# A change to a kernel

A Trainium2 kernel in raw Bass. Each change is traced through the code before it is run; then its result is given, and at the end why.

## The inputs

The reference program's inputs, by name, type and shape:

~~~text
L0_attn_x: float32 [8, 512, 128]
L0_attn_W_in: float32 [4, 128, 776]
L0_attn_conv_w: float32 [4, 512, 4]
L0_attn_conv_b: float32 [4, 512]
L0_attn_dt_bias: float32 [4, 8]
L0_attn_A_log: float32 [4, 8]
L0_attn_D: float32 [4, 8]
L0_attn_gate_norm_w: float32 [4, 256]
L0_attn_W_out: float32 [4, 256, 128]
L0_attn_block_norm_w: float32 [4, 128]
L0_attn_final_norm_w: float32 [128]
L0_ffn_norm_weight: float32 [128]
L0_ffn_router_w: float32 [8, 128]
L0_ffn_sw1: float32 [128, 512]
L0_ffn_sb1: float32 [512]
L0_ffn_sw2: float32 [512, 128]
L0_ffn_sb2: float32 [128]
L0_ffn_ew1: float32 [8, 128, 512]
L0_ffn_eb1: float32 [8, 512]
L0_ffn_ew2: float32 [8, 512, 128]
L0_ffn_eb2: float32 [8, 128]
L0_c: float32 [8, 128]
L0_wmod: float32 [128, 768]
~~~

## The kernel

This version passes the check below. Parts that the changes do not touch are left out, as marked.

~~~python
import concourse.bass as bass
from concourse import mybir
from contextlib import ExitStack
F32 = mybir.dt.float32
BF16 = mybir.dt.bfloat16
F32R = mybir.dt.float32r
ACT = mybir.ActivationFunctionType
ALU = mybir.AluOpType
AX = mybir.AxisListType
P = 128
NB, L, DM = 8, 512, 128
NL, DI, NH, HD, DS = 4, 256, 8, 32, 128
CH = 128
NC = L // CH
NE, HE = 8, 512
STEPS = NL * NB
EXPLN = "natural_log_exp_and_others"
C_WDT, C_BNW, C_CW, C_CB, C_DTB, C_NA, C_D, C_GW = 0, 32, 33, 49, 53, 54, 55, 57
NPAR = 60
NX = NE + 1
HT = HE // P
F_B1, F_B2, F_NW, F_FW, F_RW = 0, NX * HT, NX * HT + NX, NX * HT + NX + 1, NX * HT + NX + 2
NPAR2 = F_RW + NE
K_ID, K_ONE, K_MASK, K_SEL, K_SELX = 0, 128, 256, 768, 1792
K_SELD, K_M1, K_M2, K_EPS5, K_EPS8, K_TRI = 2048, 2080, 2081, 2082, 2083, 2084
NCST = K_TRI + 64
W_COL = [DI, DI + P, 2 * DI, 2 * DI + DS, 0, P]
SILU_TURN = [2, 3, 0, 1, 4, 5]
X0, X1, TB, TC = 0, 1, 2, 3
def wait(eng, sem, value):
    if isinstance(value, int) and value <= 0:
        return
    eng.wait_ge(sem, value)
def build(nc, x, w_in, w_out, par, cst, c_t, wmod, par2, w1, w2, out):
    ctx = ExitStack()
    with ctx:
        scope = [ctx]
        def sb(name, cols, dt=F32, parts=P):
            return scope[0].enter_context(nc.sbuf_tensor(name, [parts, cols], dt))
        def sem(name):
            return ctx.enter_context(nc.semaphore(name))
        bank = [ctx.enter_context(nc.psum_tensor(f"bank{i}", [P, 512], F32)) for i in range(8)]
        h = sb("h", NB * L)
        xT = sb("xT", NB * L)
        PAR = sb("PAR", NL * NPAR)
        CST = sb("CST", NCST)
        MOD = sb("MOD", 48)
# ... lines 48 to 55 left out
        ones_row = sb("ones_row", P)
        PAR2 = sb("PAR2", NPAR2)
        RAW = [sb(f"RAW{w}", NX * HE) for w in range(2)]
        scope[0] = ExitStack()
        WA = [sb(f"WA{t}", P) for t in range(6)]
        WDT = sb("WDT", 32)
        WO_raw, WO = sb("WO_raw", 2 * DM), sb("WO", 2 * DM)
        sqh, lnm, rB, hn = sb("sqh", L), sb("lnm", L), sb("rB", L), sb("hn", L)
        cv = [sb(f"cv{t}", L) for t in range(4)]
# ... lines 65 to 75 left out
        E = [sb(f"E{g}", 512) for g in range(2)]
        M = [sb(f"M{g}", 512) for g in range(2)]
        S = [None] + [sb(f"S{c}", DI) for c in range(1, NC)]
# ... lines 79 to 87 left out
        xn = sb("xn", 2 * L)
        cT, cS, wm = sb("cT", NB), sb("cS", NB), sb("wm", 6 * DM)
        gsg = sb("gsg", 16)
        scope[0].close()
        scope[0] = ctx
        WH = [sb(f"WH{w}", NX * HE, F32R) for w in range(2)]
        WL = [sb(f"WL{w}", NX * HE, F32R) for w in range(2)]
        nH, nL = sb("nH", 2 * L, F32R), sb("nL", 2 * L, F32R)
        hr = [RAW[0][:, t * L:(t + 1) * L] for t in range(HT)]
        hH = [sb(f"hH{t}", L, F32R) for t in range(HT)]
        hL = [sb(f"hL{t}", L, F32R) for t in range(HT)]
        sqf, lnf, rf, nT = sb("sqf", L), sb("lnf", L), sb("rf", L), sb("nT", L)
        pr, prx, rnk, pm, cmb, cr = [sb(n, 32) for n in ("pr", "prx", "rnk", "pm", "cmb", "cr")]
        cgt, ceq = sb("cgt", 256), sb("ceq", 256)
        csum = sb("csum", 4)
        C3 = sb("C3", P, BF16)
        CT = sb("CT", L, BF16, parts=32)
        eb, ec, acc, fo, ob = [RAW[1][:, t * L:(t + 1) * L] for t in range(5)]
        gaf = sb("gaf", NB)
        s_cst, s_x, s_par, s_mod = sem("cst_in"), sem("x_in"), sem("par_in"), sem("mod_in")
        const_v, const_p = sem("const_v"), sem("const_p")
        bn_v, rstd_a, xn_v, xt_mm, xt_ev = sem("bn_v"), sem("rstd_a"), sem("xn_v"), sem("xt_mm"), sem("xt_ev")
        cs_a, mod_mm, mod_v = sem("cs_a"), sem("mod_mm"), sem("mod_v")
        wa = [sem(f"wa{t}") for t in range(6)]
        s_wo, p4_in = sem("wo_in"), sem("p4_in")
        wdt_a, hup, sqh_a, ms_mm, rb_a, hn_v = sem("wdt_a"), sem("hup"), sem("sqh_a"), sem("ms_mm"), sem("rb_a"), sem("hn_v")
        dt_mm, pj_mm, tap_v, silu_a, dtc_v, dta_a, tr_mm = sem("dt_mm"), sem("pj_mm"), sem("tap_v"), sem("silu_a"), sem("dtc_v"), sem("dta_a"), sem("tr_mm")
        g_mm, t_mm, t_ev, d_mm, e_a, m_v, y_mm = sem("g_mm"), sem("t_mm"), sem("t_ev"), sem("d_mm"), sem("e_a"), sem("m_v"), sem("y_mm")
        px_p, st_mm, s_v, e2_mm, e2_a, yi_mm = sem("px_p"), sem("st_mm"), sem("s_v"), sem("e2_mm"), sem("e2_a"), sem("yi_mm")
        dx_v, fin_v, fin_p, wos_a = sem("dx_v"), sem("fin_v"), sem("fin_p"), sem("wos_a")
        sq_a, ss_mm, ry_a, out_mm, o_v = sem("sq_a"), sem("ss_mm"), sem("ry_a"), sem("out_mm"), sem("o_v")
        s_ffw, s_out = sem("ffw_in"), sem("out_done")
        wh_a, wl_v, c3_v = sem("wh_a"), sem("wl_v"), sem("c3_v")
        pa, pv, pm_mm = sem("prep_a"), sem("prep_v"), sem("prep_mm")
        u_mm, r_a, r_v, hi_a, lo_v, dn_mm = sem("u_mm"), sem("r_a"), sem("r_v"), sem("hi_a"), sem("lo_v"), sem("dn_mm")
        cb_mm, eo_a, ec_v, acc_p, fo_v, ft_mm, ob_a = [sem(n) for n in ("cb_mm", "eo_a", "ec_v", "acc_p", "fo_v", "ft_mm", "ob_a")]
        def steps(eng, body):
            body(0, A=True, B=False, C=False, N=True)
            body(1, A=True, B=True, C=False, N=True)
            body(2, A=True, B=True, C=True, N=True)
            with eng.Fori(3, STEPS - 1) as k:
                body(k, A=True, B=True, C=True, N=True)
            body(STEPS - 1, A=True, B=True, C=True, N=False)
            body(STEPS, A=False, B=True, C=True, N=False)
            body(STEPS + 1, A=False, B=False, C=True, N=False)
        def blocks(eng, body):
            body(0, prep=True)
            with eng.Fori(1, NB - 1) as b:
                body(b, prep=True)
            body(NB - 1, prep=False)
        block = ctx.enter_context(nc.Block())
        @block.sync
        def _(sp):
            sp.dma_start(CST[:, :], cst).then_inc(s_cst, 16)
            for q in range(4):
                sp.dma_start(xin[:, q * 1024:(q + 1) * 1024].rearrange("p (n d) -> p n d", d=DM),
                             x[q * 1024:(q + 1) * 1024, :].rearrange("(n p) d -> p n d", p=P)).then_inc(s_x, 16)
            sp.dma_start(cT[:, :], c_t).then_inc(s_mod, 16)
            sp.dma_start(wm[:, :], wmod).then_inc(s_mod, 16)
            sp.dma_start(PAR[:, :], par).then_inc(s_par, 16)
            for t in range(6):
                sp.dma_start(WA[t][:, :], w_in[0, :, W_COL[t]:W_COL[t] + P]).then_inc(wa[t], 16)
            sp.dma_start(PAR2[:, :], par2).then_inc(s_ffw, 16)
            for w, src in enumerate((w1, w2)):
                sp.dma_start(RAW[w][:, :], src).then_inc(s_ffw, 16)
            def body(k, A, B, C, N):
                if B:
                    j = k - 1
                    lj = sp.snap(j // NB)
                    wait(sp, wos_a, 2 * j)
                    sp.wait_ge(s_par, 16)
                    sp.dma_start(WO_raw[:, :].rearrange("p (t n) -> p t n", t=2),
                                 w_out[lj, :, :].rearrange("(t p) n -> p t n", p=P)).then_inc(s_wo, 16)
                if N:
                    ln = sp.snap((k + 1) // NB)
                for t in range(6):
                    if N:
                        wait(sp, pj_mm, 6 * k + t + 1)
                        sp.wait_ge(s_par, 16)
                        sp.dma_start(WA[t][:, :], w_in[ln, :, W_COL[t]:W_COL[t] + P]).then_inc(wa[t], 16)
                if A:
                    wait(sp, dtc_v, 11 * k + 9)
                    wait(sp, e2_mm, 2 * k)
                    for c in range(NC):
                        sp.dma_start(P4[:, c * CH:(c + 1) * CH], p2[32 * c:32 * c + 32, :]).then_inc(p4_in, 16)
            steps(sp, body)
            def store(b):
                sp.wait_ge(ob_a, b + 1)
                sp.wait_ge(s_ffw, 48)
                sp.dma_start(out[bass.ds(b * L, L), :].rearrange("(s p) d -> p s d", p=P),
                             ob.rearrange("p (s d) -> p s d", s=4)).then_inc(s_out, 16)
            store(0)
            with sp.Fori(1, NB) as b:
                store(b)
            sp.wait_ge(s_out, 16 * NB)
        @block.tensor
        def _(pe):
            mm = nc.tensor.matmul
            pe.wait_ge(cs_a, 1)
            pe.wait_ge(s_mod, 32)
            for i in range(6):
                ins = mm(bank[4][:, 8 * i:8 * i + 8], wm[:, i * DM:(i + 1) * DM], cS[:, :], start=True, stop=True)
            ins.then_inc(mod_mm, 1)
            pe.wait_ge(s_cst, 16)
            def turn_input(b):
                for half, free in enumerate((hup, xt_ev)):
                    wait(pe, xn_v, 3 * b + 2 + half)
                    wait(pe, free, b)
                    for n in range(4):
                        ins = nc.tensor.transpose(bank[half][:, n * P:(n + 1) * P],
                                                  xn[:, half * L + n * P:half * L + (n + 1) * P], ident)
                    ins.then_inc(xt_mm, 1)
            turn_input(0)
            with pe.Fori(1, NB) as b:
                turn_input(b)
            def body(k, A, B, C, N):
                j, i2 = k - 1, k - 2
                if A:
                    wait(pe, hn_v, k + 1)
                    wait(pe, wdt_a, k + 1)
                    wait(pe, dta_a, 6 * k)
                    for c in range(NC):
                        ins = mm(bank[4][32 * c:32 * c + 32, 0:CH], WDT[:, :], hn[:, c * CH:(c + 1) * CH],
                                 start=True, stop=True, tile_position=(0, 32 * c))
                    ins.then_inc(dt_mm, 1)
                def project(t):
                    wait(pe, wa[t], 16 * (k + 1))
                    if t < 2:
                        wait(pe, silu_a, 6 * k - 1 + t)
                    else:
                        wait(pe, tap_v, 16 * k + 4 * (t - 1))
                    mm(bank[t % 2][:, :], WA[t][:, :], hn[:, :], start=True, stop=True).then_inc(pj_mm, 1)
                if A:
                    project(0)
                    project(1)
                if C:
# ... lines 224 to 226 left out
                    mm(bank[3][:, :], mean256[:, :], sqy[1][:, :], start=False, stop=True).then_inc(ss_mm, 1)
                    wait(pe, wos_a, 2 * (i2 + 1))
                    mm(bank[2][:, :], WO[:, 0:DM], y2[0][:, :], start=True, stop=False)
                    mm(bank[2][:, :], WO[:, DM:2 * DM], y2[1][:, :], start=False, stop=True).then_inc(out_mm, 1)
                def turn(c):
                    if c == 0:
                        wait(pe, silu_a, 6 * j + 4)
                        if A:
                            wait(pe, dtc_v, 11 * k + 1)
                        else:
                            wait(pe, dta_a, 6 * k)
# ... lines 238 to 242 left out
                    dst = bank[4 if c % 2 == 0 else 3]
                    for n, t in enumerate((X0, X1, TB)):
                        ins = nc.tensor.transpose(dst[:, n * P:(n + 1) * P], xbc[t][:, c * CH:(c + 1) * CH], ident)
                    ins.then_inc(t_mm, 1)
# ... lines 247 to 266 left out
                def within(c):
                    wait(pe, m_v, 8 * j + 2 * c + 2)
                    wait(pe, px_p, 7 * j + 2 * c + 1)
                    if c == 0:
                        wait(pe, fin_v, 4 * j - 1)
                    for hh in range(NH):
                        q = 32 * (hh % 4)
                        ins = mm(bank[6 + hh // 4][q:q + 32, c * CH:(c + 1) * CH], dtx[c][:, hh * HD:(hh + 1) * HD],
                                 M[hh // 4][:, (hh % 4) * CH:(hh % 4 + 1) * CH], start=True, stop=True,
                                 tile_position=(0, q))
                    ins.then_inc(y_mm, 1)
# ... lines 278 to 312 left out
                if B:
                    wait(pe, m_v, 8 * j + 8)
                    mm(bank[5][:, 128:512], selxb[0:32, 0:P], P4[:, 128:512], start=True, stop=True).then_inc(e2_mm, 1)
                    wait(pe, s_v, 5 * j + 5)
                    for t in range(2):
# ... lines 318 to 322 left out
                if A:
                    wait(pe, dtc_v, 11 * k + 10)
                    if B:
                        wait(pe, s_v, 5 * j + 5)
                    nc.tensor.transpose(bank[4][:, 0:P], dt_[:, :], ident)
                    nc.tensor.transpose(bank[4][:, P:2 * P], wdec[:, :], ident).then_inc(tr_mm, 1)
                if B:
                    wait(pe, e2_a, 2 * j + 1)
                    mm(bank[5][:, 128:512], selxb[0:32, P:2 * P], P4[:, 128:512], start=True, stop=True).then_inc(e2_mm, 1)
                if A:
                    wait(pe, dta_a, 6 * k + 5)
                    wait(pe, dtc_v, 11 * k + 11)
                    mm(bank[4][:, 256:288], onesb[:, :], spend[:, :], start=True, stop=True).then_inc(tr_mm, 1)
                if N:
# ... lines 337 to 346 left out
            def square_mean(n):
                wait(pe, pa, 11 * n + 1)
                wait(pe, pv, 25 * n)
                mm(bank[7][:, :], mean128[:, :], sqf[:, :], start=True, stop=True).then_inc(pm_mm, 1)
            def mean(n):
                wait(pe, pv, 25 * n + 2)
                wait(pe, pa, 11 * n + 2)
                mm(bank[7][:, :], mean128[:, :], xT[:, bass.ds(n * L, L)], start=True, stop=True).then_inc(pm_mm, 1)
            def variance(n):
                wait(pe, pa, 11 * n + 4)
                mm(bank[7][:, :], mean128[:, :], sqf[:, :], start=True, stop=True).then_inc(pm_mm, 1)
            def square_mean_2(n):
                wait(pe, pa, 11 * n + 7)
                mm(bank[7][:, :], mean128[:, :], sqf[:, :], start=True, stop=True).then_inc(pm_mm, 1)
            def logits(n):
                wait(pe, pv, 25 * n + 6)
                for c in range(4):
                    ins = mm(bank[7][:, 8 * c:8 * c + 8], nT[:, c * P:(c + 1) * P], PAR2[:, F_RW:F_RW + NE],
                             start=True, stop=True)
                ins.then_inc(pm_mm, 1)
            def turn_weights(n):
                wait(pe, pv, 25 * n + 24)
                for c in range(4):
                    ins = nc.tensor.transpose(bank[7][:, :].bitcast(BF16)[0:32, c * P:(c + 1) * P],
                                              C3[:, 32 * c:32 * c + 32], idb[:, :])
                ins.then_inc(pm_mm, 1)
            NEXT = {4: square_mean, 11: mean, 16: variance, 24: square_mean_2, 29: logits}
            OWN = {2: turn_weights}
            def body_ff(b, prep):
                first = isinstance(b, int) and b == 0
                for e in range(NX):
# ... lines 378 to 383 left out
                            wait(pe, pa, 11 * b + 10)
                        if first and t == 0:
                            wait(pe, wl_v, 2 * e + 1)
                        if t < HT - 1:
                            wait(pe, r_a, 3 * q - 2 + t)
                        else:
                            wait(pe, r_v, q)
                        w = slice(e * HE + t * P, e * HE + (t + 1) * P)
                        nh = nH[:, bass.ds((b % 2) * L, L)]
                        nl = nL[:, bass.ds((b % 2) * L, L)]
                        mm(bank[t][:, :], WH[0][:, w], nh, start=True, stop=False)
                        mm(bank[t][:, :], WH[0][:, w], nl, start=False, stop=False)
                        mm(bank[t][:, :], WL[0][:, w], nh, start=False, stop=True).then_inc(u_mm, 1)
                        if down:
                            down_product(q - 1, ep, t, first)
                        if prep and HT * e + t in NEXT:
                            NEXT[HT * e + t](b + 1)
                        if HT * e + t in OWN:
                            OWN[HT * e + t](b)
                    if down and ep > 0:
                        wait(pe, ec_v, b * NE - 1 if e == 0 else b * NE + ep - 1)
                        if ep == 1:
                            wait(pe, pv, 25 * b + 25)
                            wait(pe, ob_a, b)
                        mm(bank[6][:, :], selb[0:32, (ep - 1) * P:ep * P], CT[:, :],
                           start=True, stop=True).then_inc(cb_mm, 1)
                    if e == 1 and not first:
                        turn_out(b - 1)
            def down_product(q, e, t, first):
                if t == 0:
                    wait(pe, eo_a, q if e == 0 else q - 1)
                    if first:
                        wait(pe, wl_v, 2 * e + 2)
                wait(pe, lo_v, HT * q + t + 1)
                wait(pe, hi_a, HT * q + t + 1)
                w = slice(e * HE + t * P, e * HE + (t + 1) * P)
                dst = bank[4 + e % 2]
                mm(dst[:, :], WH[1][:, w], hH[t][:, :], start=(t == 0), stop=False)
                mm(dst[:, :], WH[1][:, w], hL[t][:, :], start=False, stop=False)
                mm(dst[:, :], WL[1][:, w], hH[t][:, :], start=False, stop=(t == HT - 1)).then_inc(dn_mm, 1)
            def turn_out(b):
                wait(pe, fo_v, b + 1)
                wait(pe, ec_v, NE * (b + 1))
                for c in range(4):
                    ins = nc.tensor.transpose(bank[6][:, c * P:(c + 1) * P], fo[:, c * P:(c + 1) * P], ident)
                ins.then_inc(ft_mm, 1)
            for piece in NEXT.values():
                piece(0)
            blocks(pe, body_ff)
            for t in range(HT):
                down_product(NB * NX - 1, NX - 1, t, False)
            wait(pe, ec_v, NB * NE - 1)
            mm(bank[6][:, :], selb[0:32, (NE - 1) * P:NE * P], CT[:, :],
               start=True, stop=True).then_inc(cb_mm, 1)
            turn_out(NB - 1)
        @block.scalar
        def _(act):
            f = nc.scalar.activation
            act.wait_ge(s_mod, 32)
            f(cS[:, :], cT[:, :], ACT.Silu).then_inc(cs_a, 1)
            nc.scalar.preload_act_table_set(EXPLN)
            act.wait_ge(s_par, 16)
            act.wait_ge(s_cst, 16)
            na = PAR[:, :].rearrange("p (l n) -> p l n", n=NPAR)[:, :, C_NA]
            f(na, na, ACT.Exp).then_inc(rstd_a, 1)
            act.wait_ge(bn_v, 64)
            f(lnv[:, :], mv[:, :].rearrange("p (n two) -> p n two", two=2)[:, :, 1], ACT.Ln, bias=eps5).then_inc(rstd_a, 1)
            act.wait_ge(rstd_a, 2)
            f(rstd[:, :], lnv[:, :], ACT.Exp, scale=-0.5).then_inc(rstd_a, 1)
            act.wait_ge(mod_v, 6)
            with act.Fori(0, NB) as b:
                hb = act.snap(b * L)
                act.wait_ge(xt_mm, 2 * b + 1)
                f(h[:, bass.ds(hb, L)], bank[0][:, :], ACT.Identity, scale=MOD[:, bass.ds(b + 8, 1)],
                  bias=MOD[:, bass.ds(b, 1)]).then_inc(hup, 1)
                act.wait_ge(xt_mm, 2 * b + 2)
                f(xT[:, bass.ds(hb, L)], bank[1][:, :], ACT.Copy).then_inc(xt_ev, 1)
            def norm_square(n):
                wait(act, dt_mm, n)
                f(WDT[:, :], PAR[:, bass.ds(n // NB * NPAR + C_WDT, 32)], ACT.Copy).then_inc(wdt_a, 1)
                wait(act, hup, n + 1)
                wait(act, ms_mm, n)
                f(sqh[:, :], h[:, bass.ds(n % NB * L, L)], ACT.Square).then_inc(sqh_a, 1)
            def norm_root(n):
                wait(act, ms_mm, n + 1)
                wait(act, hn_v, n)
                f(lnm[:, :], bank[5][:, :], ACT.Ln, bias=eps5).then_inc(rb_a, 1)
                wait(act, rb_a, 2 * n + 1)
                f(rB[:, :], lnm[:, :], ACT.Exp, scale=-0.5).then_inc(rb_a, 1)
            def body(k, A, B, C, N):
                j, i2 = k - 1, k - 2
                if C:
                    for t in range(2):
# ... lines 477 to 486 left out
                if A:
                    wait(act, dtc_v, 11 * k + 1)
                    f(ax[:, :], u[:, :], ACT.Abs).then_inc(dta_a, 1)
                    wait(act, dta_a, 6 * k + 1)
# ... lines 491 to 493 left out
                def decay_exp(i):
                    wait(act, d_mm, 8 * j + i + 1)
                    wait(act, m_v, 8 * j + i - 1)
                    f(E[i % 2][:, :], bank[2 + i % 2][:, :], ACT.Exp).then_inc(e_a, 1)
# ... lines 498 to 506 left out
                if A:
                    wait(act, dtc_v, 11 * k + 4)
                    f(ecs[:, :], cum[:, :], ACT.Exp, scale=-1.0, bias=cum[:, CH - 1:CH]).then_inc(dta_a, 1)
                if B:
                    for i in range(4, 6):
                        decay_exp(i)
                    wait(act, s_wo, 16 * (j + 1))
                    wait(act, out_mm, j)
                    gw = act.snap(j // NB * NPAR + C_GW)
                    for t in range(2):
                        f(WO[:, t * DM:(t + 1) * DM], WO_raw[:, t * DM:(t + 1) * DM], ACT.Copy,
                          scale=PAR[:, bass.ds(gw + t, 1)]).then_inc(wos_a, 1)
                    for i in range(6, 8):
                        decay_exp(i)
                if N:
                    norm_square(k + 1)
                if B:
                    wait(act, e2_mm, 2 * j + 1)
                    wait(act, fin_v, 4 * j)
                    f(E2[0][:, :], bank[5][:, 128:512], ACT.Exp).then_inc(e2_a, 1)
# ... lines 527 to 530 left out
                if B:
                    wait(act, e2_mm, 2 * j + 2)
                    f(E2[1][:, :], bank[5][:, 128:512], ACT.Exp).then_inc(e2_a, 1)
                if A:
# ... lines 535 to 539 left out
                if A:
                    for turn, t in enumerate((TB, TC, X0, X1)):
                        wait(act, tap_v, 16 * k + 4 * (t + 1))
                        if t == TB:
# ... lines 544 to 549 left out
                    for t in range(2):
                        wait(act, pj_mm, 6 * k + 5 + t)
                        wait(act, fin_p, 4 * (k - 1))
                        f(zs[:, bass.ds((k % 2) * 2 * L + t * L, L)], bank[t][:, :], ACT.Silu).then_inc(silu_a, 1)
            norm_square(0)
            norm_root(0)
            steps(act, body)
            act.wait_ge(s_ffw, 48)
            act.wait_ge(hup, NB + STEPS)
            act.wait_ge(fin_v, 4 * STEPS)
            for e in range(NX):
                for w in range(2):
                    cs = slice(e * HE, (e + 1) * HE)
                    f(WH[w][:, cs], RAW[w][:, cs], ACT.Copy).then_inc(wh_a, 1)
            def root(n, count, eps):
                f(lnf[:, :], bank[7][:, :], ACT.Ln, bias=eps).then_inc(pa, 1)
                wait(act, pa, 11 * n + count)
                f(rf[:, :], lnf[:, :], ACT.Exp, scale=-0.5).then_inc(pa, 1)
            def square_h(n):
                f(sqf[:, :], h[:, bass.ds(n * L, L)], ACT.Square).then_inc(pa, 1)
            def root_h(n):
                wait(act, pm_mm, 6 * n + 1)
                root(n, 2, eps5)
            def square_x(n):
                wait(act, pv, 25 * n + 3)
                f(sqf[:, :], nT[:, :], ACT.Square).then_inc(pa, 1)
            def root_x(n):
                wait(act, pm_mm, 6 * n + 3)
                root(n, 5, eps5)
            def square_m(n):
                wait(act, pv, 25 * n + 5)
                f(sqf[:, :], nT[:, :], ACT.Square).then_inc(pa, 1)
            def root_m(n):
                wait(act, pm_mm, 6 * n + 4)
                root(n, 8, eps8)
            def halve(n):
                wait(act, pv, 25 * n + 6)
                f(nH[:, bass.ds((n % 2) * L, L)], nT[:, :], ACT.Copy).then_inc(pa, 1)
            def exp_logits(n):
                wait(act, pm_mm, 6 * n + 5)
                f(pr[:, :], bank[7][:, 0:32], ACT.Exp, scale=-1.0).then_inc(pa, 1)
            NEXT = {2: square_h, 6: root_h, 14: square_x, 18: root_x, 22: square_m, 26: root_m, 28: halve, 31: exp_logits}
            def finish(q, e):
                wait(act, dn_mm, HT * (q + 1))
                if e == 0:
                    f(acc, bank[4][:, :], ACT.Identity, bias=PAR2[:, F_B2:F_B2 + 1]).then_inc(eo_a, 1)
                else:
                    f(eb, bank[4 + e % 2][:, :], ACT.Identity,
                      bias=PAR2[:, F_B2 + e:F_B2 + e + 1]).then_inc(eo_a, 1)
            def body_ff(b, prep):
                first = isinstance(b, int) and b == 0
                for e in range(NX):
                    q = b * NX + e
                    for t in range(HT):
                        if t < HT - 1:
                            wait(act, u_mm, HT * q + t + 1)
                            wait(act, lo_v, HT * (q - 1) + t + 1)
                            f(hr[t], bank[t][:, :], ACT.Relu,
                              bias=PAR2[:, F_B1 + HT * e + t:F_B1 + HT * e + t + 1]).then_inc(r_a, 1)
                            wait(act, r_a, 3 * q + t + 1)
                        else:
# ... lines 611 to 627 left out
            def copy_out(b):
                wait(act, ft_mm, b + 1)
                wait(act, s_out, 16 * b)
                f(ob, bank[6][:, :], ACT.Copy).then_inc(ob_a, 1)
            for piece in NEXT.values():
                piece(0)
# ... lines 634 to 638 left out
        def _(dve):
            tt, ts, stt = nc.vector.tensor_tensor, nc.vector.tensor_scalar, nc.vector.scalar_tensor_tensor
            cp = nc.vector.tensor_copy
            nc.vector.memset(mean128[:, :], 1.0 / DM).then_inc(const_v, 1)
            nc.vector.memset(mean256[:, :], 1.0 / DI).then_inc(const_v, 1)
            nc.vector.memset(ones_row[:, :], 1.0).then_inc(const_v, 1)
# ... lines 645 to 651 left out
            dve.wait_ge(s_x, 64)
            with dve.Fori(0, 32) as n:
                nc.vector.bn_stats(bst[:, bass.ds(n * 6, 6)], xin[:, bass.ds(n * P, P)]).then_inc(bn_v, 1)
            dve.wait_ge(bn_v, 32)
# ... lines 656 to 675 left out
            def normalise(b):
                xb = xin[:, bass.ds(b * L, L)]
                xnv = xn[:, 0:L].rearrange("p (n d) -> p n d", d=DM)
                mean = mv[:, bass.ds(b * 8, 8)].rearrange("p (n two) -> p n two", two=2)[:, :, 0:1].to_broadcast([P, 4, DM])
                rs = rstd[:, bass.ds(b * 4, 4)].unsqueeze(2).to_broadcast([P, 4, DM])
                wait(dve, xt_mm, 2 * b)
                tt(xnv, xb.rearrange("p (n d) -> p n d", d=DM), mean, ALU.subtract).then_inc(xn_v, 1)
                wait(dve, xn_v, 3 * b + 1)
                tt(xnv, xnv, rs, ALU.mult).then_inc(xn_v, 1)
                cp(xn[:, L:2 * L], xb).then_inc(xn_v, 1)
            normalise(0)
            with dve.Fori(1, NB) as b:
                normalise(b)
            def body(k, A, B, C, N):
                j, i2 = k - 1, k - 2
                if A:
                    pk = dve.snap(k // NB * NPAR)
                    wait(dve, dt_mm, k + 1)
                    ts(u[:, :], bank[4][:, 0:CH], PAR[:, bass.ds(pk + C_DTB, 1)], None, ALU.add).then_inc(dtc_v, 1)
                def convolve(t):
                    cw = pk + C_CW + 4 * t
                    wait(dve, pj_mm, 6 * k + t + 1)
                    wait(dve, silu_a, 6 * (k - 1) + SILU_TURN[t] + 1)
                    src = bank[t % 2]
                    ts(cv[t][:, :], src[:, :], PAR[:, bass.ds(cw + 3, 1)], PAR[:, bass.ds(pk + C_CB + t, 1)],
                       ALU.mult, ALU.add).then_inc(tap_v, 1)
                    for s in range(1, 4):
                        wait(dve, tap_v, 16 * k + 4 * t + s)
                        stt(out=cv[t][:, s:L], in0=src[:, 0:L - s], scalar=PAR[:, bass.ds(cw + 3 - s, 1)],
                            in1=cv[t][:, s:L], op0=ALU.mult, op1=ALU.add).then_inc(tap_v, 1)
                def apply_decay(i):
                    c = i // 2
                    wait(dve, e_a, 8 * j + i + 1)
                    if i == 0:
                        wait(dve, g_mm, j + 1)
                    wait(dve, y_mm, 4 * j + c)
                    tt(M[i % 2][:, :].rearrange("p (n t) -> p n t", n=4),
                       E[i % 2][:, :].rearrange("p (n t) -> p n t", n=4),
                       bank[5][:, c * CH:(c + 1) * CH].unsqueeze(1).to_broadcast([P, 4, CH]),
                       ALU.mult).then_inc(m_v, 1)
# ... lines 716 to 724 left out
                if B:
                    pj = dve.snap(j // NB * NPAR)
                    for t in range(2):
                        wait(dve, silu_a, 6 * j + 3 + t)
                        wait(dve, fin_p, 4 * j - 2 + 2 * t)
                        ts(yt[t][:, :], xbc[t][:, :], PAR[:, bass.ds(pj + C_D + t, 1)], None, ALU.mult).then_inc(dx_v, 1)
                if A:
                    wait(dve, dta_a, 6 * k + 3)
                    wait(dve, tr_mm, 2 * k)
                    stt(out=dt_[:, :], in0=u[:, :], scalar=0.0, in1=ln1[:, :], op0=ALU.max, op1=ALU.add).then_inc(dtc_v, 1)
                if B:
                    apply_decay(0)
                if A:
                    wait(dve, dtc_v, 11 * k + 2)
                    ts(dA[:, :], dt_[:, :], PAR[:, bass.ds(pk + C_NA, 1)], None, ALU.mult).then_inc(dtc_v, 1)
                if B:
                    apply_decay(1)
                if A:
                    wait(dve, dtc_v, 11 * k + 3)
                    nc.vector.tensor_tensor_scan(cum[:, :], ones_row[:, :], dA[:, :], 0.0, ALU.mult, ALU.add).then_inc(dtc_v, 1)
                    convolve(2)
                    cp(p0[:, :], cum[:, :]).then_inc(dtc_v, 1)
                if B:
                    apply_decay(2)
                if A:
                    wait(dve, dtc_v, 11 * k + 5)
                    stt(out=r1[:, :], in0=p0[:, :], scalar=CST[:, K_M1:K_M1 + 1], in1=cum[:, :],
                        op0=ALU.mult, op1=ALU.add).then_inc(dtc_v, 1)
                if B:
                    apply_decay(3)
                if A:
                    wait(dve, dtc_v, 11 * k + 6)
                    cp(p1[:, :], r1[:, :]).then_inc(dtc_v, 1)
                    convolve(3)
                    wait(dve, dtc_v, 11 * k + 7)
                    stt(out=r2[:, :], in0=p1[:, :], scalar=CST[:, K_M2:K_M2 + 1], in1=r1[:, :],
                        op0=ALU.mult, op1=ALU.add).then_inc(dtc_v, 1)
                if B:
                    apply_decay(4)
                if A:
                    wait(dve, dtc_v, 11 * k + 8)
                    wait(dve, p4_in, 64 * k)
                    cp(p2[:, :], r2[:, :]).then_inc(dtc_v, 1)
                if B:
                    apply_decay(5)
                if A:
                    wait(dve, dta_a, 6 * k + 4)
                    tt(wdec[:, :], dt_[:, :], ecs[:, :], ALU.mult).then_inc(dtc_v, 1)
                    wait(dve, dtc_v, 11 * k + 9)
                    ts(spend[:, :], CST[:, K_SELD:K_SELD + 32], p2[:, CH - 1:CH], None, ALU.mult).then_inc(dtc_v, 1)
                if B:
                    apply_decay(6)
                    apply_decay(7)
                    wait(dve, st_mm, 2 * j + 1)
                    wait(dve, yi_mm, 2 * j)
                    cp(S[1][:, :], bank[4][:, 0:DI]).then_inc(s_v, 1)
                    for c in range(2, NC):
                        wait(dve, s_v, 5 * j + 2 * c - 3)
                        tt(stmp[:, :].rearrange("p (h d) -> p h d", h=NH), S[c - 1][:, :].rearrange("p (h d) -> p h d", h=NH),
                           dec[:, (c - 1) * NH:c * NH].unsqueeze(2).to_broadcast([P, NH, HD]), ALU.mult).then_inc(s_v, 1)
                        wait(dve, s_v, 5 * j + 2 * c - 2)
                        if c == 3:
                            wait(dve, st_mm, 2 * j + 2)
                        new = bank[4][:, DI:2 * DI] if c == 2 else bank[4][:, 0:DI]
                        tt(S[c][:, :], stmp[:, :], new, ALU.add).then_inc(s_v, 1)
                    for t in range(2):
                        if t == 0:
                            wait(dve, y_mm, 4 * j + 4)
                        wait(dve, dx_v, 2 * j + 1 + t)
                        tt(yt[t][:, :], yt[t][:, :], bank[6 + t][:, :], ALU.add).then_inc(fin_v, 1)
                        wait(dve, yi_mm, 2 * j + 1 + t)
                        wait(dve, e2_a, 2 * j + 1 + t)
                        tt(ti[t][:, :], bank[2 + t][:, 128:512], E2[t][:, :], ALU.mult).then_inc(fin_v, 1)
                if N:
                    norm_apply(k + 1)
            def norm_apply(n):
                wait(dve, rb_a, 2 * n + 2)
                wait(dve, pj_mm, 6 * n)
                stt(out=hn[:, :], in0=h[:, bass.ds(n % NB * L, L)], scalar=PAR[:, bass.ds(n // NB * NPAR + C_BNW, 1)],
                    in1=rB[:, :], op0=ALU.mult, op1=ALU.mult).then_inc(hn_v, 1)
            norm_apply(0)
            steps(dve, body)
            dve.wait_ge(hup, NB + STEPS)
            tt(gaf[:, :], MOD[:, 16:24], PAR2[:, F_FW:F_FW + 1].to_broadcast([P, NB]), ALU.mult).then_inc(c3_v, 1)
            nc.vector.memset(C3[:, :], 0.0).then_inc(c3_v, 1)
            dve.wait_ge(c3_v, 2)
            def v(ins, n=0, own=None):
                ins.then_inc(pv, 1)
                if own:
                    wait(dve, pv, 25 * n + own)
            def four(t):
                return t[:, :].rearrange("p (s e) -> p s e", s=4)
            def pairs(t):
                return t[:, :].rearrange("p (s e f) -> p s e f", s=4, e=NE)
            def add_mamba(n):
                xb = xT[:, bass.ds(n * L, L)]
                wait(dve, pa, 11 * n + 3)
                wait(dve, pv, 25 * n - 18)
                v(stt(out=nT[:, :], in0=h[:, bass.ds(n * L, L)], scalar=gaf[:, bass.ds(n, 1)], in1=rf[:, :],
                      op0=ALU.mult, op1=ALU.mult), n, 1)
                v(tt(xb, nT[:, :], xb, ALU.add), n, 2)
            def centre(n):
                wait(dve, pm_mm, 6 * n + 2)
                v(tt(nT[:, :], xT[:, bass.ds(n * L, L)], bank[7][:, :], ALU.subtract))
            def modulate(n):
                wait(dve, pa, 11 * n + 6)
                v(tt(nT[:, :], nT[:, :], rf[:, :], ALU.mult), n, 4)
                v(ts(nT[:, :], nT[:, :], MOD[:, bass.ds(n + 32, 1)], MOD[:, bass.ds(n + 24, 1)], ALU.mult, ALU.add))
            def scale(n):
                wait(dve, pa, 11 * n + 9)
                v(stt(out=nT[:, :], in0=nT[:, :], scalar=PAR2[:, F_NW:F_NW + 1], in1=rf[:, :], op0=ALU.mult, op1=ALU.mult))
            def halve(n):
                par = bass.ds((n % 2) * L, L)
                wait(dve, pa, 11 * n + 10)
                v(tt(nL[:, par], nT[:, :], nH[:, par].bitcast(F32), ALU.subtract))
            def sigmoid(n):
                wait(dve, pa, 11 * n + 11)
                v(ts(prx[:, :], pr[:, :], 1.0, None, ALU.add), n, 8)
                v(nc.vector.reciprocal(pm[:, :], prx[:, :]), n, 9)
            def rank(n):
                inner, outer = four(pm).unsqueeze(2).to_broadcast([P, 4, NE, NE]), four(pm).unsqueeze(3).to_broadcast([P, 4, NE, NE])
                tri = CST[:, K_TRI:K_TRI + 64].rearrange("p (e f) -> p e f", e=NE).unsqueeze(1).to_broadcast([P, 4, NE, NE])
                v(tt(pairs(cgt), inner, outer, ALU.is_gt))
                v(tt(pairs(ceq), inner, outer, ALU.is_equal), n, 11)
                v(tt(pairs(ceq), pairs(ceq), tri, ALU.mult), n, 12)
                v(tt(cgt[:, :], cgt[:, :], ceq[:, :], ALU.add), n, 13)
                v(nc.vector.tensor_reduce(rnk[:, :], cgt[:, :].rearrange("p (q f) -> p q f", f=NE), AX.X, ALU.add), n, 14)
            def routing(n):
                v(stt(out=pm[:, :], in0=rnk[:, :], scalar=1.5, in1=pm[:, :], op0=ALU.is_lt, op1=ALU.mult), n, 15)
                v(nc.vector.tensor_reduce(csum[:, :], four(pm), AX.X, ALU.add), n, 16)
                v(ts(csum[:, :], csum[:, :], 1e-6, None, ALU.add), n, 17)
                v(nc.vector.reciprocal(csum[:, :], csum[:, :]), n, 18)
                v(tt(four(cmb), four(pm), csum[:, :].unsqueeze(2).to_broadcast([P, 4, NE]), ALU.mult), n, 19)
            def parts(n):
                c3 = C3[:, :].rearrange("p (s q e) -> p s q e", s=4, q=4)
                wait(dve, pm_mm, 6 * n)
                v(cp(c3[:, :, 0, :], four(cmb)), n, 20)
                v(tt(four(cr), four(cmb), c3[:, :, 0, :], ALU.subtract), n, 21)
                v(cp(c3[:, :, 1, :], four(cr)), n, 22)
                v(tt(four(cr), four(cr), c3[:, :, 1, :], ALU.subtract), n, 23)
                v(cp(c3[:, :, 2, :], four(cr)))
            def weights_in(n):
                wait(dve, pm_mm, 6 * n + 6)
                wait(dve, cb_mm, NE * n)
                v(cp(CT[:, :], bank[7][:, :].bitcast(BF16)[0:32, 0:L]))
            NEXT = {8: add_mamba, 12: centre, 20: modulate, 27: scale, 29: halve, 32: sigmoid, 33: rank, 34: routing, 35: parts}
            OWN = {4: weights_in}
            def weigh(q, b, e):
                count = NE * b + e
                wait(dve, cb_mm, count)
                wait(dve, eo_a, q + 1)
                wait(dve, acc_p, count - 1)
                tt(ec, bank[6][:, :], eb, ALU.mult).then_inc(ec_v, 1)
            def finish(b):
                wait(dve, acc_p, NE * (b + 1))
                wait(dve, ft_mm, b)
                stt(out=fo, in0=acc, scalar=MOD[:, bass.ds(b + 40, 1)], in1=xT[:, bass.ds(b * L, L)],
                    op0=ALU.mult, op1=ALU.add).then_inc(fo_v, 1)
            def body_ff(b, prep):
                first = isinstance(b, int) and b == 0
                for e in range(NX):
                    q = b * NX + e
                    for t in range(HT):
                        if t == HT - 1:
                            wait(dve, u_mm, HT * q + t + 1)
                            wait(dve, hi_a, HT * q)
                            wait(dve, lo_v, HT * q)
                            ts(hr[t], bank[t][:, :], PAR2[:, F_B1 + HT * e + t:F_B1 + HT * e + t + 1], 0.0,
                               ALU.add, ALU.max).then_inc(r_v, 1)
                        if t == 1:
# ... lines 895 to 909 left out
            for e in range(NX):
                for w in range(2):
                    cs = slice(e * HE, (e + 1) * HE)
                    wait(dve, wh_a, 2 * e + w + 1)
                    tt(WL[w][:, cs], RAW[w][:, cs], WH[w][:, cs].bitcast(F32), ALU.subtract).then_inc(wl_v, 1)
            for piece in NEXT.values():
                piece(0)
# ... lines 917 to 921 left out
        def _(pool):
            tt = nc.gpsimd.tensor_tensor
            def body(k, A, B, C, N):
                j, i2 = k - 1, k - 2
                if C:
                    hb = h[:, bass.ds(i2 % NB * L, L)]
                    wait(pool, o_v, i2 + 1)
                    tt(hb, hb, o_sb[:, :], ALU.add).then_inc(hup, 1)
                if B:
                    wait(pool, dta_a, 6 * k - 1)
                    for c in range(NC):
                        xv = xtok[c][:, 0:DI].rearrange("p (h d) -> p h d", h=NH)
                        wait(pool, t_ev, 4 * j + c + 1)
                        wait(pool, y_mm, 4 * j - 3 + c)
                        tt(dtx[c][:, :].rearrange("p (h d) -> p h d", h=NH), xv,
                           DTW[:, 32 * c:32 * c + NH].unsqueeze(2).to_broadcast([P, NH, HD]), ALU.mult).then_inc(px_p, 1)
                        if c < NC - 1:
                            if c == 0:
                                wait(pool, st_mm, 2 * j)
                            tt(xw[c][:, :].rearrange("p (h d) -> p h d", h=NH), xv,
                               DTW[:, P + 32 * c:P + 32 * c + NH].unsqueeze(2).to_broadcast([P, NH, HD]),
                               ALU.mult).then_inc(px_p, 1)
                if B:
                    for t in range(2):
                        wait(pool, fin_v, 4 * j + 2 + 2 * t)
                        tt(yt[t][:, 128:512], yt[t][:, 128:512], ti[t][:, :], ALU.add).then_inc(fin_p, 1)
                        wait(pool, fin_p, 4 * j + 1 + 2 * t)
                        wait(pool, silu_a, 6 * j + 5 + t)
                        wait(pool, out_mm, j)
                        tt(y2[t][:, :], yt[t][:, :], zs[:, bass.ds((j % 2) * 2 * L + t * L, L)], ALU.mult).then_inc(fin_p, 1)
            steps(pool, body)
            def add_expert(count, b):
                wait(pool, ec_v, count)
                wait(pool, eo_a, NX * b + 1)
                tt(acc, acc, ec, ALU.add).then_inc(acc_p, 1)
            for e in range(1, NX):
                add_expert(e, 0)
            with pool.Fori(1, NB) as b:
                for e in range(1, NX):
                    add_expert(NE * b + e, b)
def constants():
    import numpy as np
    c = np.zeros((P, NCST), np.float32)
    p, t = np.arange(P)[:, None], np.arange(P)[None, :]
    c[:, K_ID:K_ID + P] = p == t
    c[:, K_ONE:K_ONE + P] = 1.0
    c[:, K_MASK:K_MASK + 512] = np.tile(np.where(t >= p, 0.0, -1e30), (1, 4))
    row, head = p % 32, p % 8
    used = row < 24
    c[:, K_SEL:K_SEL + 1024] = used & (head == np.arange(1024)[None, :] // P)
    c[:, K_SELX:K_SELX + 256] = used & (head == np.arange(256)[None, :] // HD)
    q = np.arange(32)[None, :]
    c[:, K_SELD:K_SELD + 32] = used & (head == q % 8) & (p // 32 == q // 8)
    c[:, K_M1] = -(row[:, 0] >= 8).astype(np.float32)
    c[:, K_M2] = -(row[:, 0] >= 16).astype(np.float32)
    c[:, K_EPS5], c[:, K_EPS8] = 1e-5, 1e-8
    e = np.arange(64)[None, :]
    c[:, K_TRI:K_TRI + 64] = (e % 8) < (e // 8)
    return c
def parameters(v):
    import numpy as np
    out = np.zeros((P, NL, NPAR), np.float32)
    w_dt = v["L0_attn_W_in"][:, :, 768:776]
    for part in range(3):
        out[:, :, C_WDT + 8 * part:C_WDT + 8 * part + 8] = w_dt.transpose(1, 0, 2)
        for c in range(NC):
            q = 32 * c + 8 * part
            out[q:q + 8, :, C_DTB] = v["L0_attn_dt_bias"].T
            out[q:q + 8, :, C_NA] = v["L0_attn_A_log"].T
    out[:, :, C_BNW] = v["L0_attn_block_norm_w"].T
    cw = v["L0_attn_conv_w"].reshape(NL, 4, P, 4)
    out[:, :, C_CW:C_CW + 16] = cw.transpose(2, 0, 1, 3).reshape(P, NL, 16)
    out[:, :, C_CB:C_CB + 4] = v["L0_attn_conv_b"].reshape(NL, 4, P).transpose(2, 0, 1)
    out[:, :, C_D:C_D + 2] = np.repeat(v["L0_attn_D"], HD, axis=1).reshape(NL, 2, P).transpose(2, 0, 1)
    out[:, :, C_GW:C_GW + 2] = v["L0_attn_gate_norm_w"].reshape(NL, 2, P).transpose(2, 0, 1)
    return out.reshape(P, NL * NPAR)
def feed_forward(v):
    import numpy as np
    out = np.zeros((P, NPAR2), np.float32)
    b1 = np.concatenate([v["L0_ffn_sb1"][None], v["L0_ffn_eb1"]])
    out[:, F_B1:F_B1 + NX * HT] = b1.reshape(NX * HT, P).T
    out[:, F_B2:F_B2 + NX] = np.concatenate([v["L0_ffn_sb2"][None], v["L0_ffn_eb2"]]).T
    out[:, F_NW] = v["L0_ffn_norm_weight"]
    out[:, F_FW] = v["L0_attn_final_norm_w"]
    out[:, F_RW:F_RW + NE] = v["L0_ffn_router_w"].T
    w1 = np.concatenate([v["L0_ffn_sw1"][None], v["L0_ffn_ew1"]]).transpose(1, 0, 2).reshape(P, NX * HE)
    w2 = np.concatenate([v["L0_ffn_sw2"][None], v["L0_ffn_ew2"]]).reshape(NX, HT, P, DM)
    w2 = w2.transpose(2, 0, 1, 3).reshape(P, NX * HE)
    return out, np.ascontiguousarray(w1), np.ascontiguousarray(w2)
def kernel(**inputs):
    import numpy as np
    import concourse.bacc as bacc
    from concourse.bass_utils import run_bass_kernel_spmd
    v = {n: np.asarray(a) for n, a in inputs.items()}
    par2, w1, w2 = feed_forward(v)
    arrays = {
        "x_in": v["L0_attn_x"].reshape(NB * L, DM),
        "w_in": v["L0_attn_W_in"],
        "w_out": v["L0_attn_W_out"],
        "par_in": parameters(v),
        "cst_in": constants(),
        "c_in": np.ascontiguousarray(v["L0_c"].T),
        "wmod_in": v["L0_wmod"],
        "par2_in": par2,
        "w1_in": w1,
        "w2_in": w2,
    }
    arrays = {n: np.ascontiguousarray(a) for n, a in arrays.items()}
    nc = bacc.Bacc("TRN2", target_bir_lowering=False, num_devices=1)
    args = [nc.dram_tensor(n, a.shape, mybir.dt.from_np(a.dtype), kind="ExternalInput").ap() for n, a in arrays.items()]
    out = nc.dram_tensor("out", (NB * L, DM), F32, kind="ExternalOutput").ap()
    build(nc, *args, out)
    r = run_bass_kernel_spmd(nc, [arrays], core_ids=[0])
    return r.results[0]["out"].reshape(NB, L, DM)
~~~

## The check

Each version is built for the chip and then run in the instruction-level simulator with its race detector on. The run must end, and the outputs must be finite and agree with the reference within bounds. A version can fail by a data race, a semaphore race, a deadlock, NaN or inf, wrong values, a read of memory that it has not written, or a refusal by the build. The simulator fills memory that was never written with NaN and refuses most reads of bytes that still belong to an earlier tile.

## Change 1, to the kernel above

~~~diff
--- before.py
+++ after.py
@@ -138,6 +138,8 @@
         block = ctx.enter_context(nc.Block())
         @block.sync
         def _(sp):
+            def rows(src, at, n):
+                return src[bass.ds(at, P * n)].rearrange("(p n) -> p n", n=n)
             sp.dma_start(CST[:, :], cst).then_inc(s_cst, 16)
             for q in range(4):
                 sp.dma_start(xin[:, q * 1024:(q + 1) * 1024].rearrange("p (n d) -> p n d", d=DM),
@@ -146,35 +148,34 @@
             sp.dma_start(wm[:, :], wmod).then_inc(s_mod, 16)
             sp.dma_start(PAR[:, :], par).then_inc(s_par, 16)
             for t in range(6):
-                sp.dma_start(WA[t][:, :], w_in[0, :, W_COL[t]:W_COL[t] + P]).then_inc(wa[t], 16)
-            sp.dma_start(PAR2[:, :], par2).then_inc(s_ffw, 16)
-            for w, src in enumerate((w1, w2)):
-                sp.dma_start(RAW[w][:, :], src).then_inc(s_ffw, 16)
+                sp.dma_start(WA[t][:, :], rows(w_in, t * P * P, P)).then_inc(wa[t], 16)
             def body(k, A, B, C, N):
                 if B:
                     j = k - 1
-                    lj = sp.snap(j // NB)
-                    wait(sp, wos_a, 2 * j)
-                    sp.wait_ge(s_par, 16)
-                    sp.dma_start(WO_raw[:, :].rearrange("p (t n) -> p t n", t=2),
-                                 w_out[lj, :, :].rearrange("(t p) n -> p t n", p=P)).then_inc(s_wo, 16)
+                    at_j, scaled = sp.snap(j // NB * (2 * DM * P)), sp.snap(2 * j)
+                    wait(sp, wos_a, scaled)
+                    sp.dma_start(WO_raw[:, :], rows(w_out, at_j, 2 * DM)).then_inc(s_wo, 16)
+                if A:
+                    decays_ready, p4_read = sp.snap(11 * k + 9), sp.snap(2 * k)
                 if N:
-                    ln = sp.snap((k + 1) // NB)
+                    at = [sp.snap((k + 1) // NB * (6 * P * P) + t * P * P) for t in range(6)]
+                    projected = [sp.snap(6 * k + t + 1) for t in range(6)]
                 for t in range(6):
                     if N:
-                        wait(sp, pj_mm, 6 * k + t + 1)
-                        sp.wait_ge(s_par, 16)
-                        sp.dma_start(WA[t][:, :], w_in[ln, :, W_COL[t]:W_COL[t] + P]).then_inc(wa[t], 16)
-                if A:
-                    wait(sp, dtc_v, 11 * k + 9)
-                    wait(sp, e2_mm, 2 * k)
+                        wait(sp, pj_mm, projected[t])
+                        sp.dma_start(WA[t][:, :], rows(w_in, at[t], P)).then_inc(wa[t], 16)
+                if A:
+                    wait(sp, dtc_v, decays_ready)
+                    if B:
+                        wait(sp, e2_mm, p4_read)
                     for c in range(NC):
                         sp.dma_start(P4[:, c * CH:(c + 1) * CH], p2[32 * c:32 * c + 32, :]).then_inc(p4_in, 16)
             steps(sp, body)
+            sp.wait_ge(s_ffw, 48)
             def store(b):
-                sp.wait_ge(ob_a, b + 1)
-                sp.wait_ge(s_ffw, 48)
-                sp.dma_start(out[bass.ds(b * L, L), :].rearrange("(s p) d -> p s d", p=P),
+                first_row, stored = sp.snap(b * L), sp.snap(b + 1)
+                sp.wait_ge(ob_a, stored)
+                sp.dma_start(out[bass.ds(first_row, L), :].rearrange("(s p) d -> p s d", p=P),
                              ob.rearrange("p (s d) -> p s d", s=4)).then_inc(s_out, 16)
             store(0)
             with sp.Fori(1, NB) as b:
@@ -427,6 +428,7 @@
                 for c in range(4):
                     ins = nc.tensor.transpose(bank[6][:, c * P:(c + 1) * P], fo[:, c * P:(c + 1) * P], ident)
                 ins.then_inc(ft_mm, 1)
+            pe.wait_ge(s_ffw, 48)
             for piece in NEXT.values():
                 piece(0)
             blocks(pe, body_ff)
@@ -804,6 +806,7 @@
                     in1=rB[:, :], op0=ALU.mult, op1=ALU.mult).then_inc(hn_v, 1)
             norm_apply(0)
             steps(dve, body)
+            dve.wait_ge(s_ffw, 48)
             dve.wait_ge(hup, NB + STEPS)
             tt(gaf[:, :], MOD[:, 16:24], PAR2[:, F_FW:F_FW + 1].to_broadcast([P, NB]), ALU.mult).then_inc(c3_v, 1)
             nc.vector.memset(C3[:, :], 0.0).then_inc(c3_v, 1)
@@ -1008,6 +1011,9 @@
     w2 = np.concatenate([v["L0_ffn_sw2"][None], v["L0_ffn_ew2"]]).reshape(NX, HT, P, DM)
     w2 = w2.transpose(2, 0, 1, 3).reshape(P, NX * HE)
     return out, np.ascontiguousarray(w1), np.ascontiguousarray(w2)
+def projection(v):
+    import numpy as np
+    return np.stack([v["L0_attn_W_in"][:, :, c:c + P] for c in W_COL], axis=1).reshape(-1)
 def kernel(**inputs):
     import numpy as np
     import concourse.bacc as bacc
@@ -1016,8 +1022,8 @@
     par2, w1, w2 = feed_forward(v)
     arrays = {
         "x_in": v["L0_attn_x"].reshape(NB * L, DM),
-        "w_in": v["L0_attn_W_in"],
-        "w_out": v["L0_attn_W_out"],
+        "w_in": projection(v),
+        "w_out": v["L0_attn_W_out"].reshape(NL, 2, P, DM).transpose(0, 2, 1, 3).reshape(-1),
         "par_in": parameters(v),
         "cst_in": constants(),
         "c_in": np.ascontiguousarray(v["L0_c"].T),
~~~

### Trace

1. The diff, hunk by hunk.
 - Hunk 1 adds the helper `rows(src, at, n)`, which reads `P * n` elements of a flat DRAM tensor as `[P, n]`.
 - Hunk 2, the start of the sync queue: the `WA[t]` loads go through `rows`; three loads, `PAR2` and `RAW[0]`, `RAW[1]`, each with `.then_inc(s_ffw, 16)`, are deleted.
 - Hunk 2, `body`: addresses and wait values are snapped early (`at_j`, `scaled`, `decays_ready`, `p4_read`, `at`, `projected`); the `s_par` waits go; the `e2_mm` wait moves under `if B`.
 - Hunk 2, the end: `sp.wait_ge(s_ffw, 48)` stands once after `steps`, and `store` snaps its row and count.
 - Hunk 3 adds `pe.wait_ge(s_ffw, 48)` before the first `NEXT` pieces.
 - Hunk 4 adds `dve.wait_ge(s_ffw, 48)` after `steps`.
 - Hunks 5 and 6 add `projection` and flatten `w_in` and `w_out` on the host.

2. Does `rows(w_in, t * P * P, P)` fetch the right block? `projection` stacks six `[4, 128, 128]` slices on axis 1, giving `[4, 6, 128, 128]`, then flattens. Block (layer, t) starts at layer * 98304 + t * 16384, and row p lies at p * 128 within it. The first load of t = 5 starts at 81920. In the body, `(k + 1) // NB * (6 * P * P) + t * P * P` gives, for k = 7, layer 1 and offset 98304 at t = 0. For k = 30, the last with N, the layer is 3 and t = 5 ends at 3 * 98304 + 98304 = 393216, which is the whole length. The address closes.

3. Does `w_out` keep its layout? The host reshape is `[NL, 2, P, DM]`, transposed to `[NL, P, 2, DM]`. A partition row is then 256 elements, t first, which matches the former `(t p) n -> p t n` load into `WO_raw`. A layer is 32768 elements, and `2 * DM * P` is 32768. At j = 31 the read ends at 131072, the tensor's end. This also closes.

4. Do the removed `s_par` waits leave a read of `PAR` unprotected? The DMA that writes it still has `.then_inc(s_par, 16)`. ScalarE runs `act.wait_ge(s_par, 16)` before its first access, the `na` exponent. VectorE's first printed `PAR` read is in `norm_apply(0)`, after `rb_a >= 2`, which ScalarE raises later than that wait. The printed sync transfers in `body` read `w_in`, `w_out` and `p2`, and no printed sync transfer reads `PAR`. No printed read of `PAR` loses its order.

5. Does the guarded `e2_mm` wait still protect `P4`? At k = 0, B is false and the old value was 0, so nothing is lost. At k = 1 the wait is for 2, the two products of j = 0. At k = 31 it is 62. In the `Fori` body B is true, so every middle trip keeps it. `decays_ready` at k = 0 is 9, the same as before. Closed by `wait(sp, e2_mm, p4_read)`.

6. Are the `WA` and `WO_raw` overwrites still held? `projected[t]` is 6 * k + t + 1: at k = 0, t = 0 it is 1, and at k = 30, t = 5 it is 186. `scaled` is 2 * j, 0 at j = 0 and 62 at j = 31. Each slot is refilled only after its reader's count, with the same values as before. A snapped 0 in `wait_ge` is met at once. The middle body holds up to sixteen snapped values; whether register allocation objects to that number is not something the Trainium skill says, and this is not counted as a fault.

7. Who raises `s_ffw` now? Before the change, the three deleted loads gave 16 each, exactly the 48 that the waits ask for. The Trainium skill's page on DMA states that a completed transfer raises its semaphore by 16 and that only the full count means the data landed. After the change, is there another increment? The added lines contain no `dma_start` into `PAR2` or `RAW` and no `.then_inc(s_ffw, ...)`. The hunk line numbers advance by +2, +1, +2, +3 and +6, which agrees with the lines shown, so the diff has no further insertion. The unprinted regions are unchanged by the diff, and the former total of 48 was wholly accounted for by printed lines. On the printed code `s_ffw` stays at 0.

8. What follows at run time? The Mamba part does not use `s_ffw` in its printed lines, so `steps` can proceed on each queue. Then four queues meet the wait:
 - sync stops at `sp.wait_ge(s_ffw, 48)` before `store(0)`;
 - TensorE stops at `pe.wait_ge(s_ffw, 48)` before `square_mean(0)`;
 - ScalarE stops at the old `act.wait_ge(s_ffw, 48)` before the `WH` copies;
 - VectorE stops at `dve.wait_ge(s_ffw, 48)` before `gaf`.
 
 GpSimd passes its own `steps` and stops in `add_expert(1, 0)` at `wait(pool, ec_v, 1)`, since `ec_v` comes from VectorE's `weigh`. No queue is left that could raise `s_ffw` from 0.

9. Could a read of never-written `RAW` or `PAR2` come first? ScalarE's `f(WH[w][:, cs], RAW[w][:, cs], ACT.Copy)` stands after its wait. VectorE's `WL` subtraction waits for `wh_a`, and its `PAR2` read in `gaf` follows the new wait. TensorE's `logits` reads `PAR2` only behind the new wait. The printed readers are all held, so no NaN read precedes the stop. The new waits even close the order between the loads and the `PAR2` readers, had the loads remained.

10. Does `store` matter? `first_row` and `stored` give 0 and 1 for b = 0, and 3584 and 8 for b = 7, in range for 4096 rows. It is never reached.

11. Weighing: the new flat reads and snapped counts hold in arithmetic. The missing producers of `s_ffw` are certain on every schedule: all five queues end in waits that nothing can meet. A refusal over registers is only a remote possibility. The forecast is a hang at the boundary between the Mamba steps and the feed-forward part.

Verdict before the run: it deadlocks (chance of passing: 3 in 100).

### Result

The version deadlocked.

~~~text
DeadlockException: Deadlock detected!
simulate(): machine quiescent with 5 timeline(s) still parked — deadlock:
  The program has branches, so an instruction said to be still to come may never run.
  Core 0: ACT is stuck at I-3347 (EventSemaphore, just before kernel.py:565): ffw_in (Sem157) is 0 and must be >= 48. Nothing found on this core adds to it.
  Core 0: SP is stuck at I-218 (EventSemaphore, just before kernel.py:178): ffw_in (Sem157) is 0 and must be >= 48. Nothing found on this core adds to it.
  Core 0: DVE is stuck at I-5354 (EventSemaphore, just before kernel.py:811): ffw_in (Sem157) is 0 and must be >= 48. Nothing found on this core adds to it.
  Core 0: PE is stuck at I-1299 (EventSemaphore, just before kernel.py:351): ffw_in (Sem157) is 0 and must be >= 48. Nothing found on this core adds to it.
  Core 0: PL is stuck at I-6553 (EventSemaphore, just before kernel.py:959): ec_v (Sem173) is 0 and must be >= 1. DVE I-5499 (TensorTensor, kernel.py:880) would add 1, but comes 80 instructions after I-5354, where DVE is stuck; 23 more instructions would add to it.
~~~

## Trying a fix

Step 7 found this fault: `ffw_in` (`s_ffw`) is 0 where ACT, SP, DVE and PE need 48, and PL waits behind DVE for `ec_v`. A repair must supply three increments of 16 by loading `PAR2`, `RAW[0]` and `RAW[1]`, before `steps` as formerly.

~~~diff
--- before.py
+++ after.py
@@ -150,4 +150,7 @@
             for t in range(6):
                 sp.dma_start(WA[t][:, :], rows(w_in, t * P * P, P)).then_inc(wa[t], 16)
+            sp.dma_start(PAR2[:, :], par2).then_inc(s_ffw, 16)
+            for w, src in enumerate((w1, w2)):
+                sp.dma_start(RAW[w][:, :], src).then_inc(s_ffw, 16)
             def body(k, A, B, C, N):
                 if B:
~~~

The three loads raise `s_ffw` to exactly 48, which meets all four waits, and VectorE can then release GpSimd. `RAW` and `PAR2` are allocated outside the scope that is closed and reused, so the early loads overlap nothing. The flat reads and the snapped counts agree with the former ones. The remaining risk is a fault in the feed-forward part, or in the order of removed `s_par` waits, that the deadlock hid; it appears small. Chance of passing: 94 in 100.

The patched version passed the check.

The run confirms that the three loads bring `s_ffw` to 48 and that no second fault was hidden; the patched version was not run on a chip. The patch cures the fault, adds no wait and takes back only the deletion of the three loads; the rest of the change stays. The words "before `steps`" above ask for too much: by the printed code the loads could also stand after `steps`, before SP's own wait (not run). The flat reads, early snaps and removed `s_par` waits passed together and were not tested one by one.

## Why change 1 failed

A wait for a count needs increments that can reach it; the rule comes from the code and the message. In the passing kernel the three loads, 3 × 16, met the waits on ScalarE and SP; change 1 deleted them and put no other increment of `s_ffw` in their place.

A chip would hang as well (not run): the Trainium skill's page on hangs lists unsatisfiable semaphore waits as a usual cause.

The trace in hindsight. The forecast was right. Step 7 decided it, and step 8 named the stop of each queue, as the message then showed. Step 7 leaned in part on the left-out regions being unchanged by the diff; "Nothing found on this core adds to it" settles that. The doubt of step 6 about sixteen snapped values (4 + 6 + 6) is settled for this build, since the program reached the simulator and the patched version keeps them all and passed. The address sums of steps 2 and 3 gain support from the patched version, which keeps those `rows` reads.

To carry over. When a change removes or moves DMA loads, list every `then_inc` that goes with them and add up what remains against each wait on that semaphore, both the kept waits and the newly added ones.
